# A change to a kernel

A Trainium2 kernel in raw Bass. Each change is traced through the code before it is run; then its result is given, and at the end why.

## The inputs

From the reference program:

~~~python
kernel_name = 'mk_seq_postln_d1_jaxref_r4_864b27'
_drawn_inputs = setup_inputs
def setup_inputs(seed: int=0):
    np.random.seed(seed)
    _w = jnp.asarray
    def _L0_attn_setup():
        import jax, jax.numpy as jnp
        import numpy as np
        B, L, DM = (4, 512, 256)
        key = jax.random.key(seed)
        ks = jax.random.split(key, 13)
        n = lambda k, shape, s=1.0: jax.random.normal(k, shape, dtype=jnp.float32) * s
        W_SCALE = 0.02
        K_SCALE = 0.02
        return {'u': n(ks[0], (B, L, DM)), 'Wq': n(ks[1], (DM, DM), W_SCALE), 'bq': n(ks[2], (DM,), W_SCALE), 'Wk': n(ks[3], (DM, DM), W_SCALE), 'bk': n(ks[4], (DM,), W_SCALE), 'Wv': n(ks[5], (DM, DM), W_SCALE), 'bv': n(ks[6], (DM,), W_SCALE), 'k_kernel': n(ks[7], (DM, L), K_SCALE), 'k_D': n(ks[8], (DM,)), 'ssm_kernel': n(ks[9], (DM, L), K_SCALE), 'D': n(ks[10], (DM,)), 'Wo': n(ks[11], (DM, DM), W_SCALE), 'bo': n(ks[12], (DM,), W_SCALE)}
    _L0_attn_in = _L0_attn_setup()
    def _L0_ffn_setup():
        import jax, jax.numpy as jnp
        import numpy as np
        import math
        BETA = 0.9
        THRESHOLD = 1.0
        NUM_STEPS = 5
        ALPHA = 2.0
        @jax.custom_vjp
        def spike_fn(u):
            return (u > 0).astype(u.dtype)
        def _spike_fwd(u):
            return (spike_fn(u), u)
        def _spike_bwd(u, g):
            s = jnp.pi / 2.0 * ALPHA * u
            return (g * (ALPHA / 2.0) / (1.0 + s * s),)
        spike_fn.defvjp(_spike_fwd, _spike_bwd)
        key = jax.random.key(seed)
        k1, k2, k3 = jax.random.split(key, 3)
        n_embd = 256
        x = jax.random.normal(k1, (4, 512, n_embd), dtype=jnp.float32)
        W_fc = jax.random.normal(k2, (4 * n_embd, n_embd), dtype=jnp.float32) / math.sqrt(n_embd)
        W_proj = jax.random.normal(k3, (n_embd, 4 * n_embd), dtype=jnp.float32) / math.sqrt(4 * n_embd)
        return {'x': x, 'W_fc': W_fc, 'W_proj': W_proj}
    _L0_ffn_in = _L0_ffn_setup()
    _d = {'L0_attn_u': _L0_attn_in['u'], 'L0_attn_Wq': _L0_attn_in['Wq'], 'L0_attn_bq': _L0_attn_in['bq'], 'L0_attn_Wk': _L0_attn_in['Wk'], 'L0_attn_bk': _L0_attn_in['bk'], 'L0_attn_Wv': _L0_attn_in['Wv'], 'L0_attn_bv': _L0_attn_in['bv'], 'L0_attn_k_kernel': _L0_attn_in['k_kernel'], 'L0_attn_k_D': _L0_attn_in['k_D'], 'L0_attn_ssm_kernel': _L0_attn_in['ssm_kernel'], 'L0_attn_D': _L0_attn_in['D'], 'L0_attn_Wo': _L0_attn_in['Wo'], 'L0_attn_bo': _L0_attn_in['bo'], 'L0_ffn_W_fc': _L0_ffn_in['W_fc'], 'L0_ffn_W_proj': _L0_ffn_in['W_proj']}
    _x0 = _d['L0_attn_u']
    _d['L0_attn_u'] = jax.random.normal(jax.random.fold_in(jax.random.key(seed), 1), (16, 512, 256), dtype=_x0.dtype)
    del _x0
    return _d
def setup_inputs(seed=0):
    import zlib
    import numpy as np
    out = dict(_drawn_inputs(seed))
    spreads = {}
    factors = {'L0_attn_bq': 8.0,
     'L0_attn_bk': 8.0,
     'L0_attn_bv': 8.0,
     'L0_attn_k_kernel': 5.25,
     'L0_attn_k_D': 2.704,
     'L0_attn_ssm_kernel': 5.227}
    for name, (base, spread) in spreads.items():
        noise = np.random.default_rng([zlib.crc32(name.encode()), seed]).standard_normal(out[name].shape)
        drawn = base * np.exp(spread * noise) if base else spread * noise
        out[name] = jnp.asarray(drawn.astype(out[name].dtype))
    for name, factor in factors.items():
        out[name] = (out[name] * factor).astype(out[name].dtype)
    return out
~~~

## The kernel

This version passes the check below. Parts that the changes do not touch are left out, as marked.

~~~python
from contextlib import ExitStack
import concourse.bass as bass
from concourse import mybir
ALU = mybir.AluOpType
ACT = mybir.ActivationFunctionType
F32 = mybir.dt.float32
F16 = mybir.dt.float16
BF16 = mybir.dt.bfloat16
I32 = mybir.dt.int32
AX = mybir.AxisListType
P = 128
B, L, D, F = 16, 512, 256, 1024
NI = L // P
DT = D // P
FT = F // P
TOK = B * L
COL = NI * B
CH = 32
NC = D // CH
G = 8
GPC = CH // G
NG = D // G
HG = G // 2
HP = P // 2
ROWS = P + D * 2 * L
# ... lines 26 to 29 left out
cW, cK1, cK2, cF, cP, cH, cLK, cLV, cBK, cBV, cL1 = range(11)
# ... lines 31 to 33 left out
    one, beta = np.float32(1.0), np.float32(0.9)
# ... lines 35 to 53 left out
def build(nc, uT, u, wcat, wk_n, wv_n, bias, bo, k1, k2, kd1, kd2, woT, wf_n, wfT, wpT, out):
    theta = spike_thresholds()
    STAIRS = 2 * len(theta)
    w16_dram = nc.dram_tensor("w16_dram", [P, NC, 2, DT * 3 * CH], F16, kind="Internal").ap()
    kpad_dram = nc.dram_tensor("kpad_dram", [2, 2, ROWS], F16, kind="Internal").ap()
    with ExitStack() as ctx:
        def sb(name, shape, dt):
            return ctx.enter_context(nc.sbuf_tensor(name, shape, dt))
        def sem(name):
            return ctx.enter_context(nc.semaphore(name))
        qy = sb("qy", [P, D * COL], F32)
        ident = sb("ident", [P, P], F32)
        st = sb("st", [P, 16], F32)
# ... lines 67 to 75 left out
        tmp1 = sb("tmp1", [P, 16], F32)
# ... lines 77 to 83 left out
        at = [0]
# ... lines 85 to 97 left out
        causal = part(0.25, None, F16)
        zeros = part(0.25, None, F16)
        bias_b = part(3, None, F32, "p (c s d) -> p c s d", c=NC, s=3)
        T = part(6 * 8, None, F16, "p (k c a n) -> p k c a n", k=6, c=HG, a=2)
        at[0] = 0
        w16 = part(6, None, F16, "p (c a x) -> p c a x", c=NC, a=2)
        at[0] = kv_at
        k_st = part(8, None, F32, "p (c t n) -> p c t n", c=2, t=DT)
        ksplit = part(8, None, F16, "p (c t a n) -> p c t a n", c=2, t=DT, a=2)
        w_st = part(6, None, F32, "p (c x) -> p c x", c=NC)
        wn_st = part(4, None, F32, "p (c t n) -> p c t n", c=2, t=DT)
        kd_st = part(0.25, None, F32)[:, 0:2 * DT].rearrange("p (c t) -> p c t", c=2)
        at[0] = 0
        wf16 = part(8, None, F16, "p (a t n) -> p a t n", a=2, t=DT)
        wp16 = part(8, None, F16, "p (a t n) -> p a t n", a=2, t=FT)
        wo = part(2, None, F32, "p (t n) -> p t n", t=DT)
        bo_b = part(1, None, F32)
        stage_at = at[0]
        wf_nat = part(8, None, F32, "p (t n) -> p t n", t=FT)
        wf_st = part(8, None, F32, "p (t n) -> p t n", t=DT)
        wp_st = part(8, None, F32, "p (t n) -> p t n", t=FT)
        junk = part(8, None, F32)
        at[0] = stage_at
        hh = part(8, None, F32, "p (r n) -> p r n", r=4)
        h16 = part(16, None, F16, "p (a f n) -> p a f n", a=2, f=FT)
        yT = part(4, None, F32, "p (t n) -> p t n", t=DT)
        rb = part(4, None, F32, "p (i n) -> p i n", i=NI)
        ub = part(8, None, F32, "p (r i n) -> p r i n", r=2, i=NI)
        yst = part(8, None, F32, "p (r i n) -> p r i n", r=2, i=NI)
        x1 = part(8, None, F32, "p (r i n) -> p r i n", r=2, i=NI)
        x16 = part(8, None, F16, "p (r a t n) -> p r a t n", r=2, a=2, t=DT)
        rl = part(16, None, F32, "p (r n) -> p r n", r=FT)
        cnt = part(2, None, BF16)
        x2 = part(4, None, F32, "p (i n) -> p i n", i=NI)
        ob = part(8, None, F32, "p (r i n) -> p r i n", r=2, i=NI)
        bst = part(0.25, None, F32)[:, 0:48].rearrange("p (s i n) -> p s i n", s=2, i=NI)
        mv = part(0.25, None, F32)[:, 0:16].rearrange("p (s i n) -> p s i n", s=2, i=NI)
# ... lines 135 to 137 left out
        ps = ctx.enter_context(nc.psum_tensor("ps", [P, 8, 512], F32))
# ... lines 139 to 141 left out
        PT = ps[:, 0:2, :]
        PW = ps[:, 2:4, :]
        PH = ps[:, 4:6, :]
        PD = ps[:, 6:8, :]
        ld_k, ld_w, ld_f, ld_b = sem("ld_k"), sem("ld_w"), sem("ld_f"), sem("ld_b")
        ld_u = [sem(f"ld_u{n}") for n in range(NU)]
        kpad_zero, kpad_hi, kpad_lo, kpad_out = sem("kpad_zero"), sem("kpad_hi"), sem("kpad_lo"), sem("kpad_out")
        id_zero, id_done = sem("id_zero"), sem("id_done")
        st_done, gm_done, um_done, gu_done = sem("st_done"), sem("gm_done"), sem("um_done"), sem("gu_done")
        squares = sem("squares")
        vlink = sem("vlink")
        scales1, scales2 = sem("scales1"), sem("scales2")
# ... lines 154 to 160 stand in the diff
        proj, proj_read = sem("proj"), sem("proj_read")
        ktmp_ready, k_hi, k_lo = sem("ktmp_ready"), sem("k_hi"), sem("k_lo")
        kv_ready, kv_hi, kv_lo = sem("kv_ready"), sem("kv_hi"), sem("kv_lo")
        y_ready = sem("y_ready")
        ld_wo = sem("ld_wo")
        ld_t = [sem(f"ld_t{n}") for n in range(2)]
        ub_ready, yst_ready = sem("ub_ready"), sem("yst_ready")
        y_turned, yT_ready, wo_done, r_ready = sem("y_turned"), sem("yT_ready"), sem("wo_done"), sem("r_ready")
        ve_ready = [sem(f"ve_ready{n}") for n in range(2)]
        rs_ready, nm_ready, x1_ready = sem("rs_ready"), sem("nm_ready"), sem("x1_ready")
        rs2_ready, nm2_ready, ob_ready = sem("rs2_ready"), sem("nm2_ready"), sem("ob_ready")
        x_turned, x_hi, x_lo = sem("x_turned"), sem("x_hi"), sem("x_lo")
        up_done, rl_ready, hh_ready = sem("up_done"), sem("rl_ready"), sem("hh_ready")
        h_hi, h_lo = sem("h_hi"), sem("h_lo")
        down_done, stair, x2_ready = sem("down_done"), sem("stair"), sem("x2_ready")
        sum_ready, sum2_ready = sem("sum_ready"), sem("sum2_ready")
        moments = [sem(f"moments{n}") for n in range(2)]
        st2_done, gm2_done, scales3 = sem("st2_done"), sem("gm2_done"), sem("scales3")
        stored = [sem(f"stored{n}") for n in range(2)]
        block = ctx.enter_context(nc.Block())
        GC = G * COL
        HC = HG * COL
        ust = qy[:, :].rearrange("p (t n) -> p t n", t=DT)
        def quarter_of(a, quarter):
            return a.rearrange("p (d i b) -> p b i d", d=CH, i=NI)[:, 4 * quarter:4 * quarter + 4]
        def dense(a):
# ... lines 187 to 192 stand in the diff
                for s in range(PAIR):
                    step(s, pair * PAIR, True)
            last = (NC // 2 - 1) * PAIR
            for s in range(PAIR):
                step(s, last, s < GPC)
        @block.sync
        def _(sp):
            for c, k in enumerate((k1, k2)):
                sp.dma_start(k_st[:, c], k.rearrange("(t p) n -> p t n", p=P)).then_inc(ld_k, 16)
            sp.dma_start(w_st, wcat).then_inc(ld_w, 16)
            for c, w in enumerate((wk_n, wv_n)):
                sp.dma_start(wn_st[:, c], w.rearrange("(t p) n -> p t n", p=P)).then_inc(ld_w, 16)
            for n in range(NU):
                sp.dma_start(ust[:, :, n * UP:(n + 1) * UP],
                             uT.rearrange("(t p) n -> p t n", p=P)[:, :, n * UP:(n + 1) * UP]).then_inc(ld_u[n], 16)
            sp.wait_ge(kpad_out, 96)
            def load_windows(conv, half, g):
# ... lines 210 to 217 stand in the diff
                             w16_dram[:, bass.ds(chunk, 1)].rearrange("p c a x -> p (c a x)")
                             ).then_inc(ld_wcur[r], 16)
            for conv, g in ((0, 0), (0, 1), (1, 0)):
                for half in range(2):
                    load_windows(conv, half, g)
            sp.wait_ge(w16_out, 16)
            load_w(0, 0)
            load_w(1, 1)
            for s in range(NG):
                chunk = s // GPC + 2
                if s % GPC == 0 and chunk < NC:
                    sp.wait_ge(proj, GPC * (chunk - 1))
                    load_w(chunk, chunk % 2)
                if s + 2 < NG:
                    for half in range(2):
                        sp.wait_ge(c1_half, 2 * s + half + 1)
                        load_windows(0, half, s + 2)
                if s:
# ... lines 236 to 250 stand in the diff
                sp.wait_ge(ob_ready, b + 1)
                sp.dma_start(out[bass.ds(b * NI, NI)].rearrange("i p n -> p i n"), ob[:, r]).then_inc(stored[r], 16)
            load_u(0, 0)
            load_u(1, 1)
            with sp.Fori(0, B // 2 - 1) as pair:
                for r in range(2):
                    b = pair * 2 + r
                    sp.wait_ge(r_ready, b + 1)
# ... lines 259 to 262 left out
            for r in range(2):
                sp.wait_ge(stored[r], 16 * (B // 2))
        @block.scalar
        def _(act):
# ... lines 267 to 269 left out
            act.dma_start(bias_b.rearrange("p c s d -> p (c s d)"), bias.partition_broadcast(P)).then_inc(ld_b, 16)
            act.wait_ge(scales1, 1)
            for c in range(2):
                nc.scalar.activation(ksplit[:, c, :, 0], k_st[:, c], ACT.Copy,
                                     scale=s1[:, cK1 + c:cK1 + c + 1]).then_inc(kpad_hi, 1)
            nc.scalar.activation(w16[:, :, 0], w_st, ACT.Copy, scale=s1[:, cW:cW + 1]).then_inc(w_hi, 1)
# ... lines 276 to 287 left out
            act.wait_ge(w16_out, 16)
            for n in range(NU):
                nc.scalar.activation(u16[:, 0, :, n * UP:(n + 1) * UP], ust[:, :, n * UP:(n + 1) * UP], ACT.Copy,
                                     scale=s2[:, 0:1]).then_inc(u_hi, 1)
            def k_part(quarter, r, n):
# ... lines 293 to 314 stand in the diff
            def y_turn(i):
                act.wait_ge(y_turned, i + 1)
                nc.scalar.activation(yT, PT, ACT.Copy).then_inc(yT_ready, 1)
            def norm(half, i, r):
                src, dst = (rb, x1[:, r]) if half == 0 else (x2, ob[:, r])
                act.wait_ge((nm_ready, nm2_ready)[half], i + 1)
                for j in range(NI):
                    last = nc.scalar.activation(dst[:, j], src[:, j], ACT.Identity, bias=nm[:, half, j:j + 1],
                                                scale=rs[:, half, j:j + 1])
                last.then_inc((x1_ready, ob_ready)[half], 1)
            def x_turn(i, r):
                act.wait_ge(x_turned, i + 1)
                nc.scalar.activation(x16[:, r, 0], PT, ACT.Copy, scale=X1S).then_inc(x_hi, 1)
            def hidden_relu(i, f):
                act.wait_ge(up_done, i * FT + f + 1)
                if not isinstance(i, int) or i >= 1:
                    act.wait_ge(hh_ready, i * FT + f - FT + 1)
                nc.scalar.activation(rl[:, f], PH[:, f % 2], ACT.Relu, scale=al[:, 4:5]).then_inc(rl_ready, 1)
            def hidden_hi(i, f):
                act.wait_ge(hh_ready, i * FT + f + 1)
                nc.scalar.activation(h16[:, 0, f], hh[:, f % 4], ACT.Copy).then_inc(h_hi, 1)
            def body(i, r, first, last):
                if not last:
                    y_turn(i + 1)
                if not first:
                    act.wait_ge(down_done, i * 2)
                for f in range(FT + 4):
                    if f < FT:
# ... lines 343 to 345 left out
                if not first:
                    act_store_wait(i, r)
                    norm(1, i - 1, 1 - r)
                if not last:
                    norm(0, i + 1, 1 - r)
                    x_turn(i + 1, 1 - r)
            def act_store_wait(i, r):
                if isinstance(i, int):
# ... lines 354 to 366 left out
            with act.Fori(1, B // 2 - 1) as pair:
                stored_turn[1] = pair
                body(pair * 2 + 1, 1, False, False)
                stored_turn[0] = pair
                body(pair * 2 + 2, 0, False, False)
            body(B - 1, 1, False, True)
            act.wait_ge(stored[1], 16 * (B // 2 - 1))
            norm(1, B - 1, 1)
        @block.gpsimd
        def _(pool):
            nc.gpsimd.memset(ident[:, :], 0.0).then_inc(id_zero, 1)
            nc.gpsimd.memset(zeros, 0.0).then_inc(kpad_zero, 1)
# ... lines 379 to 384 stand in the diff
            nc.gpsimd.affine_select(out=causal, in_=causal, compare_op=ALU.is_ge, fill=0.0,
                                    base=0, pattern=[[1, P]], channel_multiplier=-1).then_inc(id_done, 1)
            pool.wait_ge(st_done, 1)
            nc.gpsimd.partition_all_reduce(gm[:, 0:NST], st[:, 0:NST], P, bass.bass_isa.ReduceOp.max
                                           ).then_inc(gm_done, 1)
            pool.wait_ge(um_done, 1)
            nc.gpsimd.partition_all_reduce(gu[:, :], um[:, NU:NU + 1], P, bass.bass_isa.ReduceOp.max
# ... lines 392 to 396 left out
            def step(s, base, more):
                pool.wait_ge(kv_hi, base + s + 1)
                nc.gpsimd.tensor_tensor(kv16[:, s % 2, 1], vbuf[:, s // GPC, group_of(s):group_of(s) + GC],
                                        kv16[:, s % 2, 0], ALU.subtract).then_inc(kv_lo, 1)
                if more:
                    k_part(s % GPC, (s // GPC + 1) % 2, base + s + GPC)
            for quarter in range(GPC):
                k_part(quarter, 0, quarter)
            phase1(pool, step)
            pool.wait_ge(st2_done, 1)
            nc.gpsimd.partition_all_reduce(gm[:, cF:cF + 3], st[:, cF:cF + 3], P, bass.bass_isa.ReduceOp.max
                                           ).then_inc(gm2_done, 1)
            ysrc = qy[:, :].rearrange("p (d i b) -> p i d b", d=D, i=NI)
            def gather(i, r):
                if not isinstance(i, int):
                    pool.wait_ge(y_turned, i - 1)
                nc.gpsimd.tensor_copy(yst[:, r], ysrc[:, :, :, bass.ds(i, 1)].rearrange("p i d b -> p i (d b)")
                                      ).then_inc(yst_ready, 1)
            def add_bo(i, r, nth):
                pool.wait_ge(ld_t[r], 16 * nth)
                nc.gpsimd.tensor_tensor(ub[:, r], ub[:, r],
                                        bo_b[:, 0:D].unsqueeze(1).to_broadcast([P, NI, D]), ALU.add
                                        ).then_inc(ub_ready, 1)
            def h_part(i, f):
                pool.wait_ge(h_hi, i * FT + f + 1)
                nc.gpsimd.tensor_tensor(h16[:, 1, f], hh[:, f % 4], h16[:, 0, f], ALU.subtract).then_inc(h_lo, 1)
            def root(half, i):
                pool.wait_ge((r_ready, x2_ready)[half], i + 1)
                nc.gpsimd.tensor_tensor(ve[:, half], mv[:, half, :, 1], eps[:, :], ALU.add
                                        ).then_inc(ve_ready[half], 1)
# ... lines 427 to 437 stand in the diff
            def body(i, r, nth, left):
                for f in range(FT):
                    h_part(i, f)
                if left:
                    root(0, i + 1)
                if left > 1:
                    gather(i + 2, r)
                    add_bo(i + 2, r, nth)
                root(1, i)
            with pool.Fori(0, B // 2 - 1) as pair:
                body(pair * 2, 0, pair + 2, 2)
                body(pair * 2 + 1, 1, pair + 2, 2)
# ... lines 450 to 452 left out
        def _(pe):
            def project(quarter, r, n, pieces=None):
                if pieces is not None:
                    pe.wait_ge(u_lo, pieces)
                if not isinstance(n, int) or n >= 1:
                    pe.wait_ge(proj_read, n)
                for b in range(4 * quarter, 4 * quarter + 4):
                    for i in range(NI):
                        o = PA[:, b % 4, i * P:i * P + 3 * CH]
                        tok = b * L + i * P
                        k = 0
                        for t in range(DT):
                            for x, w in ((0, 0), (0, 1), (1, 0)):
                                last = nc.tensor.matmul(o, u16[:, x, t, tok:tok + P],
                                                        wcur[:, r, w, t],
                                                        start=(k == 0), stop=(k == 3 * DT - 1))
                                k += 1
# ... lines 470 to 476 stand in the diff
                        for delta in range(NI):
                            cols = (NI - delta) * B
                            for tp, xp in ((0, 0), (0, 1), (1, 0)):
                                win = T[:, 4 + half if conv else s % 2 * 2 + half, c, tp]
                                last = nc.tensor.matmul(out[:, ch * COL + delta * B:(ch + 1) * COL],
                                                        win[:, delta * P:(delta + 1) * P],
                                                        data(xp, ch)[:, 0:cols],
                                                        start=(k == 0), stop=(k == 3 * NI - 1))
                                k += 1
                    last.then_inc(done, 1)
            pe.wait_ge(ld_wcur[0], 16)
            for quarter in range(GPC):
                project(quarter, 0, quarter, (quarter + 1) * NU // GPC)
            def conv1(s, g, k_ready):
                pe.wait_ge(k_lo, k_ready)
                if not isinstance(g, int) or g >= 2:
                    pe.wait_ge(kv_ready, g - 1)
                convolve(0, PC1[:, s % 2], lambda a, ch: k16[:, s // GPC, a,
                                                             group_of(s) + ch * COL:group_of(s) + (ch + 1) * COL],
                         s, g + 1, c1_half)
            def conv2(s, g):
                pe.wait_ge(kv_lo, g + 1)
                if not isinstance(g, int) or g >= 2:
                    pe.wait_ge(y_ready, g - 1)
                convolve(1, PC2[:, s % 2], lambda a, ch: kv16[:, s % 2, a, ch * COL:(ch + 1) * COL],
                         s, g + 1, c2_half)
            def step(s, base, more, first=False):
                g = base + s
                conv1(s, g, base + (s // GPC + 1) * GPC)
                if more:
                    if s % GPC == 0:
                        pe.wait_ge(ld_wcur[(s // GPC + 1) % 2], (chunk_reg[0] + s // GPC + 1) * 16)
                    project(s % GPC, (s // GPC + 1) % 2, g + GPC)
                if not first:
                    conv2((s - 1) % PAIR, g - 1)
            chunk_reg = [0]
            for s in range(PAIR):
                step(s, 0, True, s == 0)
            with pe.Fori(1, NC // 2 - 1) as pair:
                chunk_reg[0] = pair
                for s in range(PAIR):
                    step(s, pair * PAIR, True)
            chunk_reg[0] = NC // 2 - 1
            for s in range(PAIR):
                step(s, NG - PAIR, s < GPC)
            conv2(PAIR - 1, NG - 1)
            def turn(src, done):
                for i in range(NI):
                    for t in range(DT):
                        last = nc.tensor.transpose(PT[:, t, i * P:(i + 1) * P], src[:, i, t * P:(t + 1) * P],
                                                   ident[:, :])
                last.then_inc(done, 1)
            def turn_y(i, r):
                pe.wait_ge(yst_ready, i + 1)
                if not isinstance(i, int) or i >= 1:
                    pe.wait_ge(x_lo, i)
                    pe.wait_ge(x_hi, i)
                turn(yst[:, r], y_turned)
            def project_out(i):
                pe.wait_ge(yT_ready, i + 1)
                if not isinstance(i, int) or i >= 1:
                    pe.wait_ge(r_ready, i)
                for j in range(NI):
                    for t in range(DT):
                        last = nc.tensor.matmul(PW[:, j // 2, (j % 2) * D:(j % 2 + 1) * D], yT[:, t, j * P:(j + 1) * P],
                                                wo[:, t], start=(t == 0), stop=(t == DT - 1))
                last.then_inc(wo_done, 1)
            def turn_x(i, r):
                pe.wait_ge(x1_ready, i + 1)
                turn(x1[:, r], x_turned)
            def up(i, r):
                pe.wait_ge(x_hi, i + 1)
                pe.wait_ge(x_lo, i + 1)
                for f in range(FT):
                    if not (isinstance(i, int) and i == 0 and f < 2):
                        pe.wait_ge(rl_ready, i * FT + f - 1)
                    k = 0
                    for t in range(DT):
                        for w, x in ((0, 0), (0, 1), (1, 0)):
                            last = nc.tensor.matmul(PH[:, f % 2], wf16[:, w, t, f * P:(f + 1) * P], x16[:, r, x, t],
# ... lines 557 to 594 stand in the diff
                body(pair * 2 + 2, 0, False)
            body(B - 1, 1, True)
        @block.vector
        def _(dve):
            links = [0]
            def link(ins):
                links[0] += 1
                ins.then_inc(vlink, 1)
                dve.wait_ge(vlink, links[0])
            def pow2(dst, inv, src, tmp):
                link(nc.vector.tensor_scalar(tmp, src, 1e-12, None, ALU.max))
                link(nc.vector.tensor_scalar(tmp.bitcast(I32), tmp.bitcast(I32), 0x7F800000, None, ALU.bitwise_and))
                link(nc.vector.tensor_scalar(dst.bitcast(I32), tmp.bitcast(I32), -1.0, float(268 << 23),
                                             ALU.mult, ALU.add))
                link(nc.vector.tensor_scalar(inv.bitcast(I32), dst.bitcast(I32), -1.0, float(254 << 23),
                                             ALU.mult, ALU.add))
            link(nc.vector.memset(st[:, :], 0.0))
            dve.wait_ge(ld_k, 64)
            for c in range(2):
                tap0 = k_st[:, c, :, 0:1].rearrange("p t o -> p (t o)")
                link(nc.vector.tensor_tensor(tap0, tap0, kd_st[:, c], ALU.add))
            def max_abs(dst, src, axis=AX.XY):
                link(nc.vector.tensor_reduce(dst, src, axis, ALU.max, apply_absolute_value=True))
            def max_of_row_sums(col, src, n):
                link(nc.vector.tensor_reduce(tmp1[:, 0:n], src, AX.X, ALU.add, apply_absolute_value=True))
                max_abs(st[:, col:col + 1], tmp1[:, 0:n], AX.X)
            for c in range(2):
                max_abs(st[:, cK1 + c:cK1 + c + 1], k_st[:, c])
            max_of_row_sums(cL1, k_st[:, 0], DT)
            dve.wait_ge(ld_w, 48)
            max_abs(st[:, cW:cW + 1], w_st)
# ... lines 626 to 628 left out
            for col, s in ((cBK, 0), (cBV, 1)):
                max_abs(st[:, col:col + 1], bias_b[:, :, s])
            dve.wait_ge(vlink, links[0])
            nc.vector.tensor_copy(st[:, NST:NST + 1], st[:, 0:1]).then_inc(st_done, 1)
            dve.wait_ge(gm_done, 1)
            pow2(s1[:, 0:3], i1[:, 0:3], gm[:, 0:3], tmp1[:, 0:3])
            nc.vector.memset(st[:, cF:cF + 3], 0.0).then_inc(scales1, 1)
            for c in range(2):
                dve.wait_ge(kpad_hi, c + 1)
                nc.vector.scalar_tensor_tensor(ksplit[:, c, :, 1], k_st[:, c], s1[:, cK1 + c:cK1 + c + 1],
                                               ksplit[:, c, :, 0], ALU.mult, ALU.subtract).then_inc(kpad_lo, 1)
            for n in range(NU):
                dve.wait_ge(ld_u[n], 16)
                max_abs(um[:, n:n + 1], ust[:, :, n * UP:(n + 1) * UP])
                if n == 0:
                    dve.wait_ge(w_hi, 1)
                    nc.vector.scalar_tensor_tensor(w16[:, :, 1], w_st, s1[:, cW:cW + 1], w16[:, :, 0],
                                                   ALU.mult, ALU.subtract).then_inc(w_lo, 1)
            nc.vector.tensor_reduce(um[:, NU:NU + 1], um[:, 0:NU], AX.X, ALU.max).then_inc(um_done, 1)
            dve.wait_ge(gu_done, 1)
            link(nc.vector.tensor_copy(m2[:, 0:1], gu[:, :]))
            link(nc.vector.tensor_scalar(tmp1[:, 0:1], gu[:, :], gm[:, cLV:cLV + 1], gm[:, cBV:cBV + 1],
                                         ALU.mult, ALU.add))
            link(nc.vector.tensor_scalar(m2[:, 1:2], gu[:, :], gm[:, cLK:cLK + 1], gm[:, cBK:cBK + 1],
                                         ALU.mult, ALU.add))
            link(nc.vector.tensor_scalar(m2[:, 2:3], m2[:, 1:2], gm[:, cL1:cL1 + 1], tmp1[:, 0:1],
                                         ALU.mult, ALU.mult))
            pow2(s2[:, :], i2[:, :], m2[:, 0:3], tmp1[:, 0:3])
            uw = al[:, 1:2]
            link(nc.vector.tensor_tensor(uw, i2[:, 0:1], i1[:, cW:cW + 1], ALU.mult))
            nc.vector.tensor_tensor(al[:, 0:1], uw, s2[:, 1:2], ALU.mult)
            link(nc.vector.tensor_scalar(tmp1[:, 0:1], s2[:, 2:3], i2[:, 1:2], i1[:, cK1:cK1 + 1], ALU.mult, ALU.mult))
            link(nc.vector.tensor_tensor(al[:, 2:3], tmp1[:, 0:1], uw, ALU.mult))
            nc.vector.tensor_scalar(al[:, 3:4], i2[:, 2:3], i1[:, cK2:cK2 + 1], uw, ALU.mult, ALU.mult)
            nc.vector.tensor_scalar(bias_b[:, :, 1:3], bias_b[:, :, 1:3], s2[:, 0:1], s1[:, cW:cW + 1],
                                    ALU.mult, ALU.mult)
            nc.vector.tensor_scalar(bias_b[:, :, 0], bias_b[:, :, 0], s2[:, 1:2], None, ALU.mult
                                    ).then_inc(scales2, 1)
            dve.wait_ge(scales2, 1)
            def split_u(n):
                dve.wait_ge(u_hi, n + 1)
                cols = slice(n * UP, (n + 1) * UP)
                nc.vector.scalar_tensor_tensor(u16[:, 1, :, cols], ust[:, :, cols], s2[:, 0:1], u16[:, 0, :, cols],
                                               ALU.mult, ALU.subtract).then_inc(u_lo, 1)
            def read_projection(quarter, r, n, chunk):
                dve.wait_ge(proj, n + 1)
                if not isinstance(n, int) or n >= 2:
                    dve.wait_ge(k_lo, n - 1)
                tiles = PA.rearrange("p b (i x) -> p (b i) x", i=NI)
                kt = ktmp[:, quarter % 2].rearrange("p (m d) -> p m d", d=CH)
                for s, dst in ((0, kt), (1, quarter_of(vbuf[:, r], quarter)),
                               (2, quarter_of(qy[:, bass.ds(chunk * CH * COL, CH * COL)], quarter))):
                    bb = bias_b[:, bass.ds(chunk, 1), s].to_broadcast([P, 4 * NI, CH])
                    src = tiles[:, :, s * CH:(s + 1) * CH]
                    if s == 0:
                        nc.vector.scalar_tensor_tensor(dst, src, al[:, 0:1], bb, ALU.mult, ALU.add
                                                       ).then_inc(ktmp_ready, 1)
                    else:
# ... lines 687 to 692 stand in the diff
                if quarter == 0:
                    dve.wait_ge(u_lo, 2)
                if quarter:
                    read_projection(quarter - 1, 0, quarter - 1, 0)
            read_projection(GPC - 1, 0, GPC - 1, 0)
            def times_v(s, g, n):
                dve.wait_ge(c1_half, 2 * g + 2)
                dve.wait_ge(proj_read, n)
                v = vbuf[:, s // GPC, group_of(s):group_of(s) + GC]
                nc.vector.scalar_tensor_tensor(v, PC1[:, s % 2], al[:, 2:3], v, ALU.mult, ALU.mult
                                               ).then_inc(kv_ready, 1)
            def times_q(s, g):
                dve.wait_ge(c2_half, 2 * g + 2)
# ... lines 706 to 731 stand in the diff
                for s in range(PAIR):
# ... lines 733 to 747 stand in the diff
            b32 = srh[:, :].bitcast(I32)
            link(nc.vector.tensor_scalar(b32, s1[:, cH:cH + 1].bitcast(I32), 1, None, ALU.logical_shift_right))
            link(nc.vector.tensor_scalar(b32, b32, float(127 << 22), None, ALU.add))
            link(nc.vector.tensor_scalar(b32, b32, 0x7F800000, None, ALU.bitwise_and))
            link(nc.vector.tensor_scalar(al[:, 4:5], srh[:, :], i1[:, cF:cF + 1], 1.0 / X1S, ALU.mult, ALU.mult))
            link(nc.vector.tensor_scalar(tmp1[:, 0:1], srh[:, :], srh[:, :], s1[:, cP:cP + 1], ALU.mult, ALU.mult))
# ... lines 754 to 766 stand in the diff
                    last = nc.vector.bn_stats(bst[:, half, j], src[:, j])
                last.then_inc(moments[half], 1)
                dve.wait_ge(moments[half], i + 1)
                nc.vector.memset(cell[:, half:half + 1], 0.0)
                for j in range(NI):
                    last = nc.vector.bn_aggr(mv[:, half, j], bst[:, half, j])
                last.then_inc((r_ready, x2_ready)[half], 1)
            def norm_shift(half, i):
                dve.wait_ge((rs_ready, rs2_ready)[half], i + 1)
                nc.vector.scalar_tensor_tensor(nm[:, half], mv[:, half, :, 0], -1.0, rs[:, half], ALU.mult, ALU.mult
                                               ).then_inc((nm_ready, nm2_ready)[half], 1)
            def first_sum(i, r):
                dve.wait_ge(wo_done, i + 1)
                dve.wait_ge(ub_ready, i + 1)
                if not isinstance(i, int) or i >= 1:
# ... lines 782 to 786 left out
            def split_x(i, r):
                dve.wait_ge(x_hi, i + 1)
                nc.vector.scalar_tensor_tensor(x16[:, r, 1], PT, X1S, x16[:, r, 0], ALU.mult, ALU.subtract
                                               ).then_inc(x_lo, 1)
            def square(i, f):
                dve.wait_ge(rl_ready, i * FT + f + 1)
                if not (isinstance(i, int) and i == 0 and f < 4):
                    dve.wait_ge(h_lo, i * FT + f - 3)
                nc.vector.tensor_tensor(hh[:, f % 4], rl[:, f], rl[:, f], ALU.mult).then_inc(hh_ready, 1)
            def spikes(i, half):
                dve.wait_ge(down_done, i * 2 + half + 1)
                y, c = PD[:, half], cnt[:, half * 512:(half + 1) * 512]
                for n in range(len(theta)):
                    if n == 0:
                        ins = nc.vector.tensor_scalar(c, y, th[:, 0:1], None, ALU.is_gt)
                    else:
                        dve.wait_ge(stair, i * STAIRS + half * len(theta) + n)
                        ins = nc.vector.scalar_tensor_tensor(c, y, th[:, n:n + 1], c, ALU.is_gt, ALU.add)
                    ins.then_inc(stair, 1)
            def second_sum(i, r, first):
                dve.wait_ge(stair, i * STAIRS + STAIRS)
                if not first:
                    dve.wait_ge(ob_ready, i)
                nc.vector.scalar_tensor_tensor(x2.rearrange("p i n -> p (i n)"), cnt, 1.0 / len(theta),
                                               x1[:, r].rearrange("p i n -> p (i n)"), ALU.mult, ALU.add
# ... lines 812 to 815 left out
            def body(i, r, first, last):
                for f in range(FT):
                    square(i, f)
                    if f == 0 and not first:
                        norm_shift(1, i - 1)
                if not last:
                    first_sum(i + 1, 1 - r)
                spikes(i, 0)
                if not last:
                    split_x(i + 1, 1 - r)
                spikes(i, 1)
                second_sum(i, r, first)
            body(0, 0, True, False)
            with dve.Fori(0, B // 2 - 1) as pair:
                body(pair * 2 + 1, 1, False, False)
# ... lines 831 to 857 left out
~~~

## The check

Each version is built for the chip and then run in the instruction-level simulator with its race detector on. The run must end, and the outputs must be finite and agree with the reference within bounds. A version can fail by a data race, a semaphore race, a deadlock, NaN or inf, wrong values, a read of memory that it has not written, or a refusal by the build. The simulator fills memory that was never written with NaN and refuses most reads of bytes that still belong to an earlier tile.

## Change 1, to the kernel above

~~~diff
--- before.py
+++ after.py
@@ -154,7 +154,9 @@
         w_hi, w_lo, f_hi, f_lo = sem("w_hi"), sem("w_lo"), sem("f_hi"), sem("f_lo")
         u_hi, u_lo = sem("u_hi"), sem("u_lo")
         t_in = [sem(f"t_in{n}") for n in range(6)]
+        t_zero = sem("t_zero")
         c1_masked, c2_masked = sem("c1_masked"), sem("c2_masked")
+        c1_copied, c2_copied = sem("c1_copied"), sem("c2_copied")
         c1_half, c2_half = sem("c1_half"), sem("c2_half")
         w16_out = sem("w16_out")
         ld_wcur = [sem(f"ld_wcur{r}") for r in range(2)]
@@ -187,6 +189,9 @@
             return a.rearrange("p (b i d) -> p b i d", b=4, i=NI)
         def group_of(s):
             return (s % GPC) * GC
+        def shifted(slot):
+            t = T[:, slot].rearrange("p c a n -> p (c a) n")
+            return t[HP:P, :, HP:L], t[0:HP, :, 0:L - HP]
         PAIR = 2 * GPC
         def phase1(eng, step):
             with eng.Fori(0, NC // 2 - 1) as pair:
@@ -210,8 +215,8 @@
                 row = HG * 2 * L
                 first = kpad_dram[conv, 0, P + (2 * g + half) * row:]
                 slot = 4 + half if conv else g % 2 * 2 + half
-                sp.dma_start(T[:, slot].rearrange("p c a n -> p (c a n)"),
-                             bass.AP(first.tensor, first.offset, [[ROWS - HP, 2], [-1, HP], [1, row]])
+                sp.dma_start(T[0:HP, slot].rearrange("p c a n -> p (c a n)"),
+                             bass.AP(first.tensor, first.offset, [[ROWS - HP // 2, 2], [-1, HP // 2], [1, row]])
                              ).then_inc(t_in[slot], 16)
             def load_w(chunk, r):
                 sp.dma_start(wcur[:, r].rearrange("p a t x -> p (a t x)"),
@@ -236,15 +241,15 @@
                     for half in range(2):
                         sp.wait_ge(c2_half, 2 * s + half - 1)
                         load_windows(1, half, s)
-                if s == NG - GPC + 1:
+                if s == NG - GPC:
                     sp.wait_ge(proj, GPC * NC)
                     sp.dma_start(wf_nat, wf_n.rearrange("(t p) n -> p t n", p=P)).then_inc(ld_f, 16)
+                if s == NG - GPC + 1:
                     sp.dma_start(wf_st, wfT.rearrange("(t p) n -> p t n", p=P)).then_inc(ld_f, 16)
+                if s == NG - GPC + 2:
                     sp.dma_start(wp_st, wpT.rearrange("(t p) n -> p t n", p=P)).then_inc(ld_f, 16)
-                    sp.dma_start(wo, woT.rearrange("(t p) n -> p t n", p=P)).then_inc(ld_wo, 16)
-                    sp.dma_start(bo_b[:, 0:D], bo.partition_broadcast(P)).then_inc(ld_wo, 16)
-            sp.wait_ge(f_lo, 2)
-            sp.wait_ge(y_ready, NG)
+            sp.dma_start(wo, woT.rearrange("(t p) n -> p t n", p=P)).then_inc(ld_wo, 16)
+            sp.dma_start(bo_b[:, 0:D], bo.partition_broadcast(P)).then_inc(ld_wo, 16)
             def load_u(b, r):
                 sp.dma_start(ub[:, r], u[bass.ds(b * NI, NI)].rearrange("i p n -> p i n")).then_inc(ld_t[r], 16)
             def store(b, r):
@@ -293,22 +298,34 @@
                 act.wait_ge(ktmp_ready, n + 1)
                 nc.scalar.activation(quarter_of(k16[:, r, 0], quarter), dense(ktmp[:, quarter % 2]), ACT.Copy
                                      ).then_inc(k_hi, 1)
-            def step(s, base, more):
+            def copy_windows(g):
+                for half in range(2):
+                    act.wait_ge(c2_masked, 2 * g + half + 1)
+                    nc.scalar.activation(*shifted(4 + half), ACT.Copy).then_inc(c2_copied, 1)
+            def step(s, base, more, first=False):
                 act.wait_ge(kv_ready, base + s + 1)
                 nc.scalar.activation(kv16[:, s % 2, 0], vbuf[:, s // GPC, group_of(s):group_of(s) + GC], ACT.Copy
                                      ).then_inc(kv_hi, 1)
+                if not first:
+                    copy_windows(base + s - 1)
                 if more:
                     k_part(s % GPC, (s // GPC + 1) % 2, base + s + GPC)
-                if isinstance(base, int) and s == PAIR - 2:
-                    act.wait_ge(ld_f, 48)
-                    for t in range(FT):
-                        nc.scalar.activation(junk[:, t * D:(t + 1) * D], wf_nat[:, t], ACT.Square,
-                                             accum_out=tmp1[:, 8 + t:9 + t]).then_inc(squares, 1)
             act.wait_ge(kpad_out, 96)
             act.wait_ge(w_lo, 1)
             for quarter in range(GPC):
                 k_part(quarter, 0, quarter)
-            phase1(act, step)
+            for s in range(PAIR):
+                step(s, 0, True, s == 0)
+            with act.Fori(1, NC // 2 - 1) as pair:
+                for s in range(PAIR):
+                    step(s, pair * PAIR, True)
+            for s in range(PAIR):
+                step(s, NG - PAIR, s < GPC)
+            act.wait_ge(ld_f, 48)
+            for t in range(FT):
+                nc.scalar.activation(junk[:, t * D:(t + 1) * D], wf_nat[:, t], ACT.Square,
+                                     accum_out=tmp1[:, 8 + t:9 + t]).then_inc(squares, 1)
+            copy_windows(NG - 1)
             act.wait_ge(scales3, 1)
             nc.scalar.activation(wf16[:, 0], wf_st, ACT.Copy, scale=s1[:, cF:cF + 1]).then_inc(f_hi, 1)
             nc.scalar.activation(wp16[:, 0], wp_st, ACT.Copy, scale=s1[:, cP:cP + 1]).then_inc(f_hi, 1)
@@ -379,6 +396,7 @@
             nc.gpsimd.memset(causal, 1.0).then_inc(id_zero, 1)
             nc.gpsimd.memset(half_neg[:, :], -0.5).then_inc(id_zero, 1)
             nc.gpsimd.memset(eps[:, :], EPS).then_inc(id_zero, 1)
+            nc.gpsimd.memset(T[HP:P].rearrange("p k c a n -> p (k c a) n")[:, :, 0:HP], 0.0).then_inc(t_zero, 1)
             pool.wait_ge(id_zero, 4)
             nc.gpsimd.affine_select(out=ident[:, :], in_=ident[:, :], compare_op=ALU.not_equal, fill=1.0,
                                     base=0, pattern=[[-1, P]], channel_multiplier=1).then_inc(id_done, 1)
@@ -427,11 +445,10 @@
                 pool.wait_ge(ve_ready[half], i + 1)
                 nc.gpsimd.tensor_tensor(rs[:, half], ve[:, half], half_neg[:, :], ALU.pow
                                         ).then_inc((rs_ready, rs2_ready)[half], 1)
+            pool.wait_ge(ld_wo, 32)
+            add_bo(0, 0, 1)
             pool.wait_ge(y_ready, NG)
-            pool.wait_ge(ld_wo, 32)
-            pool.wait_ge(f_lo, 2)
             gather(0, 0)
-            add_bo(0, 0, 1)
             gather(1, 1)
             root(0, 0)
             add_bo(1, 1, 1)
@@ -470,7 +487,7 @@
                 last.then_inc(proj, 1)
             def convolve(conv, out, data, s, nth, done):
                 for half in range(2):
-                    pe.wait_ge((c1_masked, c2_masked)[conv], 2 * nth + half - 1)
+                    pe.wait_ge((c1_copied, c2_copied)[conv], 2 * nth + half - 1)
                     for c in range(HG):
                         ch = half * HG + c
                         k = 0
@@ -557,38 +574,44 @@
                                                     start=(k == 0), stop=(k == 3 * DT - 1))
                             k += 1
                     last.then_inc(up_done, 1)
+            def down_part(i, j, f, h, w, first, last):
+                return nc.tensor.matmul(PD[:, j // 2, (j % 2) * D:(j % 2 + 1) * D],
+                                        h16[:, h, f, j * P:(j + 1) * P], wp16[:, w, f], start=first, stop=last)
+            def down_first(i):
+                if not isinstance(i, int) or i >= 1:
+                    pe.wait_ge(stair, i * STAIRS)
+                for f in range(FT):
+                    pe.wait_ge(h_hi, i * FT + f + 1)
+                    for j in (0, 2):
+                        for w in range(2):
+                            down_part(i, j, f, 0, w, f == 0 and w == 0, False)
+                for f in range(FT):
+                    pe.wait_ge(h_lo, i * FT + f + 1)
+                    for j in (0, 2):
+                        down_part(i, j, f, 1, 0, False, f == FT - 1)
             def down(i, j):
-                if j == 0:
-                    pe.wait_ge(h_lo, (i + 1) * FT)
-                    pe.wait_ge(h_hi, (i + 1) * FT)
-                    if not isinstance(i, int) or i >= 1:
-                        pe.wait_ge(stair, i * STAIRS)
-                k = 0
                 for f in range(FT):
                     for h, w in ((0, 0), (0, 1), (1, 0)):
-                        last = nc.tensor.matmul(PD[:, j // 2, (j % 2) * D:(j % 2 + 1) * D],
-                                                h16[:, h, f, j * P:(j + 1) * P], wp16[:, w, f],
-                                                start=(k == 0), stop=(k == 3 * FT - 1))
-                        k += 1
-                if j % 2:
-                    last.then_inc(down_done, 1)
+                        last = down_part(i, j, f, h, w, f == 0 and (h, w) == (0, 0), f == FT - 1 and h == 1)
+                last.then_inc(down_done, 1)
             def body(i, r, last):
                 if not last:
                     turn_y(i + 1, 1 - r)
                 up(i, r)
                 if not last:
                     project_out(i + 1)
-                for j in range(NI):
-                    down(i, j)
-                    if j == 2 and not last:
-                        turn_x(i + 1, 1 - r)
+                down_first(i)
+                down(i, 1)
+                if not last:
+                    turn_x(i + 1, 1 - r)
+                down(i, 3)
             pe.wait_ge(id_done, 1)
+            turn_y(0, 0)
             pe.wait_ge(ld_wo, 32)
+            project_out(0)
+            turn_x(0, 0)
             pe.wait_ge(f_lo, 2)
             pe.wait_ge(f_hi, 2)
-            turn_y(0, 0)
-            project_out(0)
-            turn_x(0, 0)
             body(0, 0, False)
             with pe.Fori(0, B // 2 - 1) as pair:
                 body(pair * 2 + 1, 1, False)
@@ -687,6 +710,8 @@
                         last = nc.vector.tensor_tensor(dst, src.rearrange("p (b i) d -> p b i d", i=NI),
                                                        bb.rearrange("p (b i) d -> p b i d", i=NI), ALU.add)
                 last.then_inc(proj_read, 1)
+            dve.wait_ge(id_done, 2)
+            dve.wait_ge(t_zero, 1)
             for quarter in range(GPC):
                 for n in range(quarter * NU // GPC, (quarter + 1) * NU // GPC):
                     split_u(n)
@@ -706,26 +731,35 @@
                 q = qy[:, bass.ds(g * GC, GC)]
                 nc.vector.scalar_tensor_tensor(q, PC2[:, s % 2], al[:, 3:4], q, ALU.mult, ALU.mult
                                                ).then_inc(y_ready, 1)
-            def mask(conv, s, g):
+            def mask(conv, s, g, half):
+                slot = 4 + half if conv else s % 2 * 2 + half
+                dve.wait_ge(t_in[slot], 16 * (g + 1) if conv else 8 * (g - s % 2) + 16)
+                tri = T[0:HP, slot].rearrange("p c a n -> p (c a) n")[:, :, 0:HP]
+                nc.vector.tensor_tensor(tri, tri, causal[0:HP, 0:HP].unsqueeze(1).to_broadcast([HP, 2 * HG, HP]),
+                                        ALU.mult).then_inc((c1_masked, c2_masked)[conv], 1)
+            def windows1(s, g):
                 for half in range(2):
-                    slot = 4 + half if conv else s % 2 * 2 + half
-                    dve.wait_ge(t_in[slot], 16 * (g + 1) if conv else 8 * (g - s % 2) + 16)
-                    tri = T[:, slot].rearrange("p c a n -> p (c a) n")[:, :, 0:P]
-                    nc.vector.tensor_tensor(tri, tri, causal.unsqueeze(1).to_broadcast([P, 2 * HG, P]), ALU.mult
-                                            ).then_inc((c1_masked, c2_masked)[conv], 1)
+                    mask(0, s, g, half)
+                for half in range(2):
+                    dve.wait_ge(c1_masked, 2 * g + half + 1)
+                    nc.vector.tensor_copy(*shifted(s % 2 * 2 + half)).then_inc(c1_copied, 1)
+            def windows2(s, g):
+                for half in range(2):
+                    mask(1, s, g, half)
             def step(s, base, more, chunk, first=False):
                 g = base + s
-                mask(0, s, g)
                 if not (first and s < 2):
                     times_q((s - 2) % PAIR, g - 2)
+                if not (isinstance(base, int) and g == NG - 1):
+                    windows1((s + 1) % PAIR, g + 1)
                 times_v(s, g, base + (s // GPC + 1) * GPC)
+                if not (first and s == 0):
+                    windows2(s, g - 1)
                 if more:
                     if s % GPC == 0 and not (first and s == 0):
                         dve.wait_ge(kv_lo, g)
                     read_projection(s % GPC, (s // GPC + 1) % 2, g + GPC, chunk + s // GPC + 1)
-                if not (first and s == 0):
-                    mask(1, s, g - 1)
-            dve.wait_ge(id_done, 2)
+            windows1(0, 0)
             for s in range(PAIR):
                 step(s, 0, True, 0, True)
             with dve.Fori(1, NC // 2 - 1) as pair:
@@ -733,15 +767,14 @@
                     step(s, pair * PAIR, True, pair * 2)
             for s in range(PAIR):
                 step(s, NG - PAIR, s < GPC, NC - 2)
-                if s == PAIR - 2:
-                    dve.wait_ge(ld_f, 48)
-                    max_abs(st[:, cF:cF + 1], wf_st)
-                    max_abs(st[:, cP:cP + 1], wp_st)
-                    dve.wait_ge(squares, FT)
-                    max_abs(tmp1[:, 0:1], tmp1[:, 8:16], AX.X)
-                    nc.vector.tensor_scalar(st[:, cH:cH + 1], tmp1[:, 0:1], float(D) * 1.001, None, ALU.mult
-                                            ).then_inc(st2_done, 1)
-            mask(1, 0, NG - 1)
+            dve.wait_ge(ld_f, 48)
+            max_abs(st[:, cF:cF + 1], wf_st)
+            max_abs(st[:, cP:cP + 1], wp_st)
+            dve.wait_ge(squares, FT)
+            max_abs(tmp1[:, 0:1], tmp1[:, 8:16], AX.X)
+            nc.vector.tensor_scalar(st[:, cH:cH + 1], tmp1[:, 0:1], float(D) * 1.001, None, ALU.mult
+                                    ).then_inc(st2_done, 1)
+            windows2(0, NG - 1)
             times_q(PAIR - 2, NG - 2)
             dve.wait_ge(gm2_done, 1)
             pow2(s1[:, 3:6], i1[:, 3:6], gm[:, 3:6], tmp1[:, 0:3])
@@ -754,13 +787,13 @@
             for n, edge in enumerate(theta):
                 last = nc.vector.tensor_scalar(th[:, n:n + 1], tmp1[:, 0:1], edge, None, ALU.mult)
             last.then_inc(scales3, 1)
-            times_q(PAIR - 1, NG - 1)
             dve.wait_ge(f_hi, 1)
             nc.vector.scalar_tensor_tensor(wf16[:, 1], wf_st, s1[:, cF:cF + 1], wf16[:, 0],
                                            ALU.mult, ALU.subtract).then_inc(f_lo, 1)
             dve.wait_ge(f_hi, 2)
             nc.vector.scalar_tensor_tensor(wp16[:, 1], wp_st, s1[:, cP:cP + 1], wp16[:, 0],
                                            ALU.mult, ALU.subtract).then_inc(f_lo, 1)
+            times_q(PAIR - 1, NG - 1)
             def norm_factors(half, i, src):
                 dve.wait_ge((sum_ready, sum2_ready)[half], i + 1)
                 for j in range(NI):
~~~

### Trace

1. Hunks in order.
- Semaphores `t_zero`, `c1_copied`, `c2_copied` added.
- `shifted(slot)` returns `t[64:128, :, 64:512]` (destination) and `t[0:64, :, 0:448]` (source).
- `load_windows` fills only `T[0:64, slot]`, AP `[[ROWS-32, 2], [-1, 32], [1, row]]`.
- SP: the three `ld_f` loads move to s = 28, 29, 30; `wo`, `bo_b` loads move behind the loop; `sp.wait_ge(f_lo, 2)` and `sp.wait_ge(y_ready, NG)` removed.
- Pool: memset of `T[64:128][:, :, 0:64]`, incrementing `t_zero`.
- Pool: `add_bo(0, 0, 1)` moved before `y_ready`; `pool.wait_ge(f_lo, 2)` removed.
- PE: `convolve` waits on `c*_copied`.
- PE: `down_first` interleaves j = 0, 2; `f_lo`/`f_hi` waits move behind `turn_x(0, 0)`.
- DVE: `id_done`, `t_zero` waits before the first `split_u`.
- DVE: 64×64 mask, `windows1`, `windows2`, reordered `step`.
- DVE: `ld_f` statistics behind the loop; `times_q(PAIR-1, NG-1)` moved after both `f_lo` increments.

2. Constants: NC = 8, GPC = 4, NG = 32, HG = 4, PAIR = 8, HP = 64. The printed `part` sizes are KiB per partition (`k_st` = 2·2·512·4 B = 8 KiB). `at[0] = 0` stands before `w16` and before `wf16`, so these regions alias the start of the arena.

3. Window contents. Before, partition p = 64a+b read plane a at offset −64a−b; now p = 32a+b reads plane a at −32a−b, i.e. −p again, given that both planes hold the same kernel (the writer of `kpad_dram` is left out). Row p, column n holds k[n−p]. The copy puts row p, column n into row p+64, column n+64: k[(n+64)−(p+64)], consistent. The mask zeroes n < p on rows 0..63, which lies inside columns 0..63. Rows 64..127, columns 0..63 rely on the memset staying in place; neither the DMA (partitions 0:64) nor the copies (columns 64:512) touch them. The copies have one SBUF input; whether the builder accepts an output starting at partition 64 for an input at 0, the Trainium skill does not say.

4. Does the Pool memset of `T` collide with an alias? It has no wait in front. `T` follows `causal`, `zeros`, `bias_b` and the omitted parts of lines 85–97. `w16` covers [0, 6) KiB; `k_st` … `kd_st` start at `kv_at` and cover 26.25 KiB. The offsets of `kv_at` and `T` are left out, so this cannot be decided. The first window DMA writes disjoint partitions. PE's reads of the zeros are ordered: `t_zero` → DVE → `c1_copied` → PE.

5. Window counters. `windows1(0, 0)`: `t_in[0]` ≥ 16, masks raise `c1_masked` to 2, copies raise `c1_copied` to 2; PE conv1 g = 0 (nth = 1) waits 1, 2. At g = 14, `windows1(7, 15)`: slots 2, 3, wait 8·(15−1)+16 = 128, the eighth load. At g = 31 it is skipped. The copy for g+1 overwrites the upper half that PE read at g−1; the load of g+1 waited `c1_half` ≥ 2(g−1)+half+1, and the mask waits on that load. The reload over the copy's source waits on `c1_half`, which PE raises after `c1_copied`. Slots 4, 5 follow the same chain through `c2_half` ≥ 2s+half−1. Closed by those waits.

6. Deadlock? DVE step g: `times_q(g−2)` needs conv2(g−2) at the end of PE step g−1, which needs ACT `copy_windows(g−2)` in ACT step g−1, behind `kv_ready` ≥ g (DVE step g−1) and `c2_masked` from `windows2(g−2)` (DVE step g−1). All earlier. `windows2(g−1)` needs SP iteration g−1's load after conv2(g−2), already met. At s = 28 SP waits `proj` ≥ 32 before iteration 29. The last project has n = 31, at PE step g = 27, which needs `proj_read` ≥ 31 from DVE step 26. No cycle. Tail: ACT Squares, then `copy_windows(31)` waits on `windows2(0, 31)`, which follows DVE's `squares` ≥ 8. Acyclic.

7. Layout of the second phase, in KiB: `wf16` 0–8, `wp16` 8–16, `wo` 16–18, `bo_b` 18–19, `stage_at` = 19. Staging: `wf_nat` 19–27, `wf_st` 27–35, `wp_st` 35–43, `junk` 43–51. Reuse from 19: `hh` 19–27, `h16` 27–43, `yT` 43–47, `rb` 47–51, `ub` 51–59, `yst` 59–67, `x1` 67–75, `x16` 75–83.

8. The `ld_f` loads still follow `sp.wait_ge(proj, 32)`, one iteration earlier than before; `wo`, `bo_b` follow it in SP's order. They keep the guard they had.

9. Does the earlier `load_u` hit live first-phase memory? `load_u(0, 0)` and `load_u(1, 1)` write `ub` (51–59 KiB) right after the loop. SP's last waits are now `proj` ≥ 32, `c1_half` ≥ 60 (s = 29) and `c2_half` ≥ 62 (s = 31). The removed `y_ready` ≥ 32 covered conv2(31) and `times_q(31)`. Still live then: `T` slots 4, 5, `kv16`, `qy`; conv1(31) precedes conv2(30) on PE, so `k16` and slots 0–3 are finished. If the omitted first part is `u16` (2·2·8192·2 B = 64 KiB), it would cover 0–64 and be dead after `proj` ≥ 32; its position is left out. The guard `proj` on the staging loads (19–43 KiB) shows at least that range is dead then; for 51–59 the lines are not printed. `add_bo(0)` waits `ld_t[0]` ≥ 16 and `ld_wo` ≥ 32.

10. Does the removed `pool.wait_ge(f_lo, 2)` expose staging memory? `gather` waits `y_ready` ≥ 32, raised by `times_q(31)`, now issued on DVE after both `f_lo` instructions, the second having waited `f_hi` ≥ 2. `yst` (59–67) does not overlap the staging anyway. `yT` and `rb` overlap `junk`; the Squares precede `y_turn` on ACT and completed before DVE's `squares` ≥ 8, hence before `y_ready` ≥ 32 → `yst_ready` → `y_turned`. `hh` and `h16` overlap `wf_nat`, `wf_st`, `wp_st`; their writers follow `up_done`, after `pe.wait_ge(f_lo, 2)`. Closed.

11. `f_lo` split reads `tmp1`? It does not; `times_q` touches `qy`, PSUM and `al[:, 3:4]`, none written by the moved neighbours.

12. `down_first`. j = 0 writes bank 6 columns 0:256, j = 2 bank 7 columns 0:256: one open group per bank. The Trainium skill, "PSUM — Partial Sum Buffer", warns that a second `first_mm` clears the bank's bits; j = 1 and j = 3 start only after j = 0, 2 have stopped, and clearing leaves data. `down_done` becomes 2i+1 after j = 1, 2i+2 after j = 3, as before. `spikes(i, 0)` reads bank 6 while PE writes bank 7. `stair` ≥ i·STAIRS guards both banks. `h_lo` waits cover all eight f before `down(i, 1)`. Rewriting `h16` for i+1 sits behind `act.wait_ge(down_done, i*2)`.

13. Does moving `turn_x(i+1)` before `down(i, 3)` block? It needs `x1_ready`, from ACT `norm(0, i+1)` after `norm(1, i−1)`, via `first_sum(i+1)` ahead of `spikes(i, 0)` on DVE; none needs `down_done` ≥ 2i+2. `PT` reuse: `turn_x` follows `project_out`'s `yT_ready` wait.

14. Weighing. Counters, window contents and PSUM groups close on printed lines. Open and undecidable: the offsets behind steps 4 and 9, and the partition-shifted copies. The riskiest new access is the early `load_u` into `ub`, held only by `sp.wait_ge(proj, GPC * NC)` and the last `c2_half` wait; next the unguarded `T` memset. No printed line shows a fault, so the forecast is a pass, with a data race as the likeliest alternative.

Verdict before the run: it passes the check (chance of passing: 62 in 100).

### Result

The version failed with a data race.

~~~text
RaceCondition: Serialization hazard (Pool instruction with Q7 core 4 writing SBUF partitions 64-79 then Pool instruction with Q7 core 0 writing SBUF partitions 64-79): the earlier instruction is Pool instruction #9 and engine Pool is only synchronized with Pool instructions through #4 when the current instruction issues; two Q7 cores both reading, or both writing, the same 16 SBUF partitions at the same time can corrupt data and hang the Pool engine (seen on trn2 hardware). Make the Pool engine wait for the earlier instruction's completion before it issues the current one.
Earlier instruction:
I-1130 :  PL Memset out=[dt.float32@eps_set:[[4, 128], [1, 4]]] mode=Const constant=925353388  update:S[id_zero]++1
Current instruction:
I-1131 :  PL Memset out=[dt.float16@arena_set+5200384:[[80384, 64], [512, 48], [1, 64]]] mode=Const constant=0  update:S[t_zero]++1
~~~

## Trying a fix

The message names two neighbouring Pool memsets: I-1130 fills `eps` on partitions 0-127, and I-1131 is the added memset of `T[HP:P]`, 64 partitions from 64. Cores are counted from an operand's start partition, so partitions 64-79 belong to core 4 in the first and core 0 in the second. `pool.wait_ge(id_zero, 4)` stands only after both, so core 0 may start while core 4 still writes. The added memset line set this off. The same slip follows it: the first `affine_select` returns 64-79 to core 4, and `id_zero` does not count the `T` memset. A repair that keeps this memset at this place on Pool must separate it on both sides. Placing it behind the existing `id_zero` wait gives the first side; a Pool wait on `t_zero` gives the second.

~~~diff
--- before.py
+++ after.py
@@ -397,6 +397,7 @@
             nc.gpsimd.memset(half_neg[:, :], -0.5).then_inc(id_zero, 1)
             nc.gpsimd.memset(eps[:, :], EPS).then_inc(id_zero, 1)
+            pool.wait_ge(id_zero, 4)
             nc.gpsimd.memset(T[HP:P].rearrange("p k c a n -> p (k c a) n")[:, :, 0:HP], 0.0).then_inc(t_zero, 1)
-            pool.wait_ge(id_zero, 4)
+            pool.wait_ge(t_zero, 1)
             nc.gpsimd.affine_select(out=ident[:, :], in_=ident[:, :], compare_op=ALU.not_equal, fill=1.0,
                                     base=0, pattern=[[-1, P]], channel_multiplier=1).then_inc(id_done, 1)
~~~

The four `id_zero` increments include the one of `eps`, the last memset before `T`, and `t_zero` is raised once, before both `affine_select` calls issue. Both waits can be met without another engine, so no deadlock is added. The main remaining risk is a second fault hidden so far: the race stopped the run early, and the early `load_u`, the shifted copies and the reordered tail have not been exercised. A pass is likelier than not. Chance of passing: 77 in 100.

The patched version passed the check.

The pass confirms the cure: the two Pool waits keep the `T` memset from overlapping its neighbours on either side. No run tested either wait alone, so the need for `pool.wait_ge(t_zero, 1)` rests on the code. Given up is any overlap of that memset with `eps` and the first `affine_select`; the rest of the change stays. The patched version was not run on a chip.

## Why change 1 failed

The deciding rule comes from the message: two Q7 cores must not both read, or both write, the same 16 SBUF partitions at once, even at different bytes. The Trainium skill, "GPSIMD Engine Reference", agrees that consecutive Pool instructions are no barrier between cores. Before the change the memsets likely kept one core assignment. On trn2 such meetings have been seen to corrupt data and hang the engine; whether they occur depends on timing.

The trace in hindsight. Step 4 reached the line, asked whether the memset would "collide with an alias?" and wrote "It has no wait in front". It also looked at the first window DMA and at PE's reads, but never examined the `eps` memset before it or the first `affine_select` after it. The printed code showed the signs: `T[HP:P]` starts at partition 64 and stands above `pool.wait_ge(id_zero, 4)`. Step 14's "No printed line shows a fault" is therefore false; it listed "the unguarded `T` memset" only for aliasing.

The message places `T`: 5200384 − 64·80384 = 55808 fp16 elements, 109 KiB, ending at 157 KiB. That clears `w16` (0–6) and `ub` (51–59).

The early `load_u` of step 9 and the shifted copies of step 3 remain in the patched version, which passes; that settles nothing about the chip. The counts of steps 5, 6, 7 and 9 recount correctly.

Step 8's "one iteration earlier than before" is true of `wf_nat` only: `wf_st` stays at s = 29 and `wp_st` moves to 30. Step 9's list of live memory leaves out `vbuf`, which Pool's last `kv16` write may still use after `c2_half` ≥ 62. Step 13's premise is false: the old loop already issued `turn_x(i + 1, 1 - r)` before `down(i, 3)`, after j = 2. Step 14's claim that the window contents "close on printed lines" is false as well: step 3 took it as given that both planes hold the same kernel, and the writer of `kpad_dram` is left out. None of these slips touches the fault.

To carry over. When a change adds or moves a GpSimd compute instruction, compare the start partitions and ranges of its operands, such as `T[HP:P]`, with those of the Pool instructions before and after it that no wait separates from it, even where the tensors differ. Where two of them give the same 16 partitions to different cores, both reading or both writing, look for a completion wait between the two.
